# Routing inversion: token numbers carried as one bf16 code through the slot inversion and spread, decoded from the PSUM bits

A Trainium2 kernel in raw Bass, reviewed for correctness before it was run.

## The reference

~~~python
import numpy as np
import jax
import jax.numpy as jnp
def _softmax(x, axis=-1):
    return jax.nn.softmax(x, axis=axis)
def _gelu(x):
    return jax.nn.gelu(x, approximate=True)
def _silu(x):
    return jax.nn.silu(x)
def _sigmoid(x):
    return jax.nn.sigmoid(x)
def _layernorm(x, axis=-1, eps=1e-05):
    m = jnp.mean(x, axis=axis, keepdims=True)
    v = jnp.var(x, axis=axis, keepdims=True)
    return (x - m) / jnp.sqrt(v + eps)
def _scatter_add(tgt, idx, src, axis=0):
    return tgt.at[idx].add(src)
def _segment_sum(src, seg, n):
    return jax.ops.segment_sum(src, seg, n)
kernel_name = 'mk_cond_resid_d1_seqx_r2_3a38c0'
def setup_inputs(seed: int=0):
    np.random.seed(seed)
    _w = jnp.asarray
    def _rec_inputs():
        import jax
        import jax.numpy as jnp
        _rk = jax.random.key(seed)
        x = -0.0003929 + 0.9999 * jax.random.normal(jax.random.fold_in(_rk, 1), (8, 1024, 512), jnp.float32)
        _lenS = 1024 - jax.random.randint(jax.random.fold_in(_rk, 7), (8,), 0, max(1, 1024 // 4) + 1, jnp.int32)
        _lenS2 = 1024 - jax.random.randint(jax.random.fold_in(_rk, 8), (8,), 0, max(1, 1024 // 4) + 1, jnp.int32)
        itok_BxS_2_50255 = jax.random.randint(jax.random.fold_in(_rk, 11), (8, 1024), 2, 25128, jnp.int32)
        cond_1024 = -0.00920427 + 1.00102 * jax.random.normal(jax.random.fold_in(_rk, 12), (8, 512), jnp.float32)
        return (x, itok_BxS_2_50255, cond_1024)
    x, itok_BxS_2_50255, cond_1024 = _rec_inputs()
    def _L0_cond_setup():
        import jax, jax.numpy as jnp
        import numpy as np
        HASH_PRIME = 5099
        MIN_CAPACITY = 4
        key = jax.random.key(seed)
        ks = jax.random.split(key, 8)
        B, T, D, F, E = (8, 1024, 512, 1024, 16)
        return {'x': jax.random.normal(ks[0], (B, T, D), dtype=jnp.float32), 'token_ids': jax.random.randint(ks[1], (B, T), 0, 50257, dtype=jnp.int32), 'shift_state': jax.random.normal(ks[2], (B, D), dtype=jnp.float32), 'time_maa_k': jax.random.uniform(ks[3], (D,), dtype=jnp.float32), 'time_maa_r': jax.random.uniform(ks[4], (D,), dtype=jnp.float32), 'w_recept': jax.random.normal(ks[5], (D, D), dtype=jnp.float32) * 0.02, 'w_key': jax.random.normal(ks[6], (E, D, F), dtype=jnp.float32) * 0.02, 'w_value': jax.random.normal(ks[7], (E, F, D), dtype=jnp.float32) * 0.02}
    _L0_cond_all = _L0_cond_setup()
    _L0_cond_in = {k: v for k, v in _L0_cond_all.items() if k in ('time_maa_k', 'time_maa_r', 'w_recept', 'w_key', 'w_value')}
    del _L0_cond_all
    return {'x': x, 'itok_BxS_2_50255': itok_BxS_2_50255, 'cond_1024': cond_1024, 'L0_cond_time_maa_k': _L0_cond_in['time_maa_k'], 'L0_cond_time_maa_r': _L0_cond_in['time_maa_r'], 'L0_cond_w_recept': _L0_cond_in['w_recept'], 'L0_cond_w_key': _L0_cond_in['w_key'], 'L0_cond_w_value': _L0_cond_in['w_value']}
def reference(x, itok_BxS_2_50255, cond_1024, L0_cond_time_maa_k, L0_cond_time_maa_r, L0_cond_w_recept, L0_cond_w_key, L0_cond_w_value):
    import jax
    import jax.numpy as jnp
    def _L0_cond_ref(x, token_ids, shift_state, time_maa_k, time_maa_r, w_recept, w_key, w_value):
        import jax, jax.numpy as jnp
        import numpy as np
        HASH_PRIME = 5099
        MIN_CAPACITY = 4
        B, T, D = x.shape
        E = w_key.shape[0]
        N = B * T
        C = max(MIN_CAPACITY, N // E)
        xprev = jnp.concatenate([shift_state[:, None, :], x[:, :-1]], axis=1)
        dxprev = xprev - x
        xk = x + dxprev * time_maa_k
        xr = x + dxprev * time_maa_r
        e_idx = token_ids.reshape(N).astype(jnp.int32) * HASH_PRIME % E
        onehot = (e_idx[:, None] == jnp.arange(E, dtype=jnp.int32)[None, :]).astype(jnp.int32)
        pos = jnp.take_along_axis(jnp.cumsum(onehot, axis=0), e_idx[:, None], axis=1)[:, 0] - 1
        keep = pos < C
        slot = jnp.where(keep, e_idx * C + pos, E * C)
        xk_flat = xk.reshape(N, D)
        buf = jnp.zeros((E * C + 1, D), dtype=x.dtype).at[slot].set(xk_flat)
        expert_in = buf[:E * C].reshape(E, C, D)
        h = jnp.square(jax.nn.relu(jnp.einsum('ecd,edf->ecf', expert_in, w_key)))
        expert_out = jnp.einsum('ecf,efd->ecd', h, w_value)
        out_pad = jnp.concatenate([expert_out.reshape(E * C, D), jnp.zeros((1, D), dtype=x.dtype)], axis=0)
        y = out_pad[slot].reshape(B, T, D)
        r = jax.nn.sigmoid(jnp.einsum('btd,ed->bte', xr, w_recept))
        return r * y
    x = x + _L0_cond_ref(x, itok_BxS_2_50255, cond_1024, L0_cond_time_maa_k, L0_cond_time_maa_r, L0_cond_w_recept, L0_cond_w_key, L0_cond_w_value)
    return x
_drawn_inputs = setup_inputs
def setup_inputs(seed=0):
    import zlib
    import numpy as np
    out = dict(_drawn_inputs(seed))
    spreads = {}
    factors = {'cond_1024': 8.0, 'L0_cond_time_maa_r': 8.0, 'L0_cond_w_recept': 6.101}
    for name, (base, spread) in spreads.items():
        noise = np.random.default_rng([zlib.crc32(name.encode()), seed]).standard_normal(out[name].shape)
        drawn = base * np.exp(spread * noise) if base else spread * noise
        out[name] = jnp.asarray(drawn.astype(out[name].dtype))
    for name, factor in factors.items():
        out[name] = (out[name] * factor).astype(out[name].dtype)
    return out
~~~

## The kernel before

This version passed the check below.

Parts that the change does not touch are left out, as marked.

~~~python
import math
from contextlib import ExitStack
import concourse.bass as bass
from concourse import mybir
F32 = mybir.dt.float32
F32R = mybir.dt.float32r
BF16 = mybir.dt.bfloat16
I32 = mybir.dt.int32
ALU = mybir.AluOpType
ACT = mybir.ActivationFunctionType
AX_X = mybir.AxisListType.X
HASH_PRIME = 5099
P = 128
RAW_SLOTS = 3
H_SLOTS = 3
X_SLOTS = 3
BLOCK = 32
MIX_SLOTS = 5
WARM = 8
R_BANKS = 7
HALF = 256
JB = 2
def moe_token_shift(nc, x, pairs, xs_t, ids, maa_k, maa_r, w_recept_t, w_key, w_value, out, gates):
    B, T = ids.shape
    E, D, F = w_key.shape
    N = B * T
    C = N // E
    J = N // P
    ST = C // P
    A = N // P
    G = N // C
    Q = P // BLOCK
    DQ = D // Q
    SB = C // BLOCK
    GB = T // C
    JG = J // JB
    KD, KF = D // P, F // P
    assert E & (E - 1) == 0 and E * C == N and T & (T - 1) == 0 and T % J == 0 and T % C == 0
    assert D == 512 and F == 2 * D and ST == KD == Q == 4 and KF == 8 and G == 16
    assert DQ == KD * BLOCK
    unhash = pow(HASH_PRIME, -1, E)
    CHUNK = F
    FPC = CHUNK // D
    NCH = KD + KF // FPC
    N_CONST = 8
    PE_COUNT, PE_DROP, PE_INVERT, PE_SPREAD = 12, 22, 41, 44
    DVE_ROUTE = (6, 8, 14, 16, 18, 19, 24, 25, 26, 28, 29, 30, 32, 33, 34, 36, 37, 42, 45)
    FIRST_XK = (60, 61, 62, 63)
    FIRST_KEY = (46, 49, 52, 55)
    with ExitStack() as ctx:
        def sb(name, shape, dt):
            return ctx.enter_context(nc.sbuf_tensor(name, shape, dt))
        def psum(name):
            return ctx.enter_context(nc.psum_tensor(name, [P, 512], F32))
        def sem(name):
            return ctx.enter_context(nc.semaphore(name))
        ident = sb("ident", [P, P], F32)
        maar = sb("maar", [P, KD], F32)
        keep_r = sb("keep_r", [P, KD], F32)
        warm = sb("warm", [P, 512], BF16)
        maak = sb("maak", [P, KD], F32)
        sigmoid_table = sb("sigmoid_table", [P, 1], F32)
        mask = sb("mask", [P, A], F32)
        row_tok = sb("row_tok", [P, A], I32)
        row_pair = sb("row_pair", [P, E * SB], I32)
        raw = sb("raw", [P, RAW_SLOTS, CHUNK], F32)
        gate = sb("gate", [P, ST, D], F32)
        phase1_words = []
        with ExitStack() as phase1:
            def p1(name, shape, dt=F32):
                phase1_words.append(math.prod(shape[1:]))
                return phase1.enter_context(nc.sbuf_tensor(name, shape, dt))
            xT = p1("xT", [P, X_SLOTS, KD, 1 + C])
            wr_raw = p1("wr_raw", [P, KD, D])
            wr_hi = p1("wr_hi", [P, KD, D], F32R)
            wr_lo = p1("wr_lo", [P, KD, D], F32R)
            mix = p1("mix", [P, MIX_SLOTS, C])
            xr_hi = p1("xr_hi", [P, 2, KD, C], F32R)
            xr_lo = p1("xr_lo", [P, 2, KD, C], F32R)
        pair_odd = sb("pair_odd", [P, SB, 2 * DQ], F32)
        wv_hi = sb("wv_hi", [P, KF, D], F32R)
        wv_lo = sb("wv_lo", [P, KF, D], F32R)
        hid = sb("hid", [P, H_SLOTS, C], F32)
        h_hi = sb("h_hi", [P, KF, C], F32R)
        h_lo = sb("h_lo", [P, KF, C], F32R)
        sb("phase1_rest", [P, sum(phase1_words) - 4 * KF * C - H_SLOTS * C - SB * 2 * DQ], F32)
        with ExitStack() as routing:
            def rt(name, shape, dt=F32):
                return routing.enter_context(nc.sbuf_tensor(name, shape, dt))
            residue = rt("residue", [P, E], I32)
            residue_b = rt("residue_b", [P, E], BF16)
            segment = rt("segment", [P, E, J], BF16)
            onehot = rt("onehot", [P, E, J], BF16)
            cum = rt("cum", [P, E, J])
            prod = rt("prod", [P, E, J])
            tri = rt("tri", [P, P], BF16)
            ones = rt("ones", [P, P], BF16)
            totals = rt("totals", [P, E], BF16)
            drop_total = rt("drop_total", [P, 1], BF16)
            index_b = rt("index_b", [P, P, JB], BF16)
            index_j = rt("index_j", [P, J], BF16)
            oh_b = rt("oh_b", [P, JG, P, JB], BF16)
            oh_a = rt("oh_a", [P, JG, A, JB], BF16)
            oh_aw = rt("oh_aw", [P, JG, 2, A, JB], BF16)
            b_b = rt("b_b", [P, J], BF16)
            a_b = rt("a_b", [P, J], BF16)
            wide = {name: rt(name, [P, J], dt) for name, dt in (
                ("id_i", I32), ("id_low", I32), ("id_low_b", BF16), ("e_i", I32), ("e_f", F32),
                ("slot_keep", F32), ("within", F32), ("keep", F32), ("drop", F32), ("drop_cum", F32),
                ("drop_rank", F32), ("slot_drop", F32), ("slot_diff", F32), ("slot_i", I32),
                ("b_i", I32), ("a_i", I32), ("ones_j", F32))}
            slot_base = rt("slot_base", [P, E])
            off = rt("off", [P, E])
            filled = rt("filled", [P, E])
            empty = rt("empty", [P, E])
            empty_incl = rt("empty_incl", [P, E])
            empty_excl = rt("empty_excl", [P, E])
            lane = rt("lane", [P, 1])
            slot_pos = rt("slot_pos", [P, ST])
            select = rt("select", [P, Q, Q, BLOCK])
            lane_i = rt("lane_i", [P, 1], I32)
            quarter_i = rt("quarter_i", [P, 1], I32)
            quarter = rt("quarter", [P, 1])
            tok_j = rt("tok_j", [P, A])
            tok_f = rt("tok_f", [P, A])
        id_i = wide["id_i"][:, :]
        wk_hi = sb("wk_hi", [P, KD, F], F32R)
        wk_lo = sb("wk_lo", [P, KD, F], F32R)
        xrow = sb("xrow", [P, ST, D], F32)
        pair_even = sb("pair_even", [P, SB, 2 * DQ], F32)
        prev_t = sb("prev_t", [P, 2, C], F32)
        cur_t = sb("cur_t", [P, 2, C], F32)
        xk_hi = sb("xk_hi", [P, KD, C], F32R)
        xk_lo = sb("xk_lo", [P, KD, C], F32R)
        pair = [pair_even, pair_odd]
        acc = [psum(f"acc{i}") for i in range(R_BANKS)]
        rt_bank = psum("rt_bank")
        def r_bank(n):
            return acc[(n + (R_BANKS - G * ST % R_BANKS)) % R_BANKS]
        count_ps = rt_bank[:, 0:2 * E]
        drop_ps = rt_bank[:, 2 * E:2 * E + 1]
        inv_ps = rt_bank[:, P:P + 2 * A]
        tok_ps = rt_bank[:, 2 * P:2 * P + Q * A]
        s_ids = sem("s_ids")
        s_maar = sem("s_maar")
        s_warm = sem("s_warm")
        s_keep = sem("s_keep")
        s_x_half = sem("s_x_half")
        s_wr_half = sem("s_wr_half")
        s_diff = sem("s_diff")
        s_hi_half = sem("s_hi_half")
        s_maak = sem("s_maak")
        s_wrec = [sem(f"s_wrec{k}") for k in range(KD)]
        s_raw = [sem(f"s_raw{i}") for i in range(RAW_SLOTS)]
        s_x = [[sem(f"s_x{b}{k}") for k in range(KD)] for b in range(X_SLOTS)]
        s_store = [sem(f"s_store{t}") for t in range(ST)]
        s_cur = [sem(f"s_cur{t}") for t in range(ST)]
        s_pair = [sem(f"s_pair{b}") for b in range(2)]
        s_gat = [sem(f"s_gat{t}") for t in range(ST)]
        s_scat = [sem(f"s_scat{t}") for t in range(ST)]
        s_zero = sem("s_zero")
        s_ident = sem("s_ident")
        s_table = sem("s_table")
        s_const = sem("s_const")
        s_index = sem("s_index")
        s_route = sem("s_route")
        s_totals = sem("s_totals")
        s_drops = sem("s_drops")
        s_count = sem("s_count")
        s_oh = sem("s_oh")
        s_inv = sem("s_inv")
        s_tok = sem("s_tok")
        s_spread = sem("s_spread")
        s_rows = sem("s_rows")
        s_wrhi = sem("s_wrhi")
        s_wrlo = sem("s_wrlo")
        s_base = sem("s_base")
        s_mix = sem("s_mix")
        s_rhi = sem("s_rhi")
        s_rlo = sem("s_rlo")
        s_R = sem("s_R")
        s_chunk = sem("s_chunk")
        s_sig = sem("s_sig")
# ... lines 184 to 230 left out
                sp.dma_start(wr_raw[:, k, :], w_recept_t[k * P:(k + 1) * P, :]).then_inc(s_wrec[k], 16)
            for k in range(KD):
                load_group(1, k)
            sp.dma_start(id_i, ids.rearrange("b (q j) -> (b q) j", j=J)).then_inc(s_ids, 16)
            sp.dma_start(maak[:, :], maa_k[:, :]).then_inc(s_maak, 16)
            for n in range(RAW_SLOTS):
                load_weight(n)
            for k in range(KD):
                load_group(2, k)
            for g in range(G):
                if g + X_SLOTS < G:
                    for k in range(KD):
                        load_group(g + X_SLOTS, k)
                for c in range(KD):
                    if FIRST_KEY[c] // KD == g:
                        load_weight(RAW_SLOTS + c)
                store_gates(g)
            for n in range(RAW_SLOTS + KD, E * NCH):
                load_weight(n)
        @block.gpsimd
        def _(pool):
            small_ints = {"allow_small_or_imprecise_dtypes": True}
            pool.memset(warm[:, :], 0.0).then_inc(s_warm, 1)
            pool.memset(ident[:, :], 0.0).then_inc(s_zero, 1)
            pool.wait_ge(s_zero, 1)
            pool.affine_select(out=ident[:, :], in_=ident[:, :], compare_op=ALU.not_equal, fill=1.0,
                               base=0, pattern=[[-1, P]], channel_multiplier=1).then_inc(s_ident, 1)
            pool.iota(residue[:, :], [[unhash, E]], base=0, channel_multiplier=0).then_inc(s_table, 1)
            pool.wait_ge(s_maar, 16)
            pool.tensor_scalar(keep_r[:, :], maar[:, :], -1.0, 1.0, ALU.mult, ALU.add).then_inc(s_keep, 1)
            pool.memset(segment[:, :, :], 1.0).then_inc(s_zero, 1)
            pool.wait_ge(s_zero, 2)
            pool.memset(segment[:, :, 0:1], 0.0).then_inc(s_table, 1)
            pool.memset(tri[:, :], 1.0).then_inc(s_zero, 1)
            pool.memset(ones[:, :], 1.0).then_inc(s_const, 1)
            pool.wait_ge(s_zero, 3)
            pool.affine_select(out=tri[:, :], in_=tri[:, :], compare_op=ALU.is_gt, fill=0.0,
                               base=0, pattern=[[1, P]], channel_multiplier=-1).then_inc(s_const, 1)
            pool.iota(slot_base[:, :], [[C, E]], base=-1, channel_multiplier=0,
                      **small_ints).then_inc(s_const, 1)
            pool.memset(wide["ones_j"][:, :], 1.0).then_inc(s_const, 1)
            pool.iota(lane[:, :], [[0, 1]], base=0, channel_multiplier=1,
                      **small_ints).then_inc(s_const, 1)
            pool.iota(lane_i[:, :], [[0, 1]], base=0, channel_multiplier=1).then_inc(s_const, 1)
            pool.iota(slot_pos[:, :], [[P, ST]], base=0, channel_multiplier=1,
                      **small_ints).then_inc(s_const, 1)
            pool.iota(index_j[:, :], [[1, J]], base=0, channel_multiplier=0,
                      **small_ints).then_inc(s_const, 1)
            pool.iota(index_b[:, :, :], [[1, P], [0, JB]], base=0, channel_multiplier=0,
                      **small_ints).then_inc(s_index, 1)
            def gather(table, e, t, rows, dst, s):
                a = e * ST + t
                pool.indirect_dma_start(dst, None, table,
                                        bass.IndirectOffsetOnAxis(rows[:, a:a + 1], 0)).then_inc(s, 16)
            def gather_cur(e, t):
                if e > 0:
                    pool.wait_ge(s_scat[t], 16 * e)
                gather(x, e, t, row_tok, xrow[:, t, :], s_cur[t])
            def gather_gate(e, t):
                if e > 0:
                    pool.wait_ge(s_res, (e - 1) * ST + t + 1)
                gather(gates, e, t, row_tok, gate[:, t, :], s_gat[t])
            def gather_pairs(e):
                if e >= 2:
                    pool.wait_ge(s_block, 2 * KD * (e - 1))
                for i in range(SB):
                    a = e * SB + i
                    pool.indirect_dma_start(pair[e % 2][:, i, :], None, pairs,
                                            bass.IndirectOffsetOnAxis(row_pair[:, a:a + 1], 0)).then_inc(
                                                s_pair[e % 2], 16)
            def scatter(e, t):
                a = e * ST + t
                pool.wait_ge(s_res, e * ST + t + 1)
                pool.indirect_dma_start(out, bass.IndirectOffsetOnAxis(row_tok[:, a:a + 1], 0),
                                        xrow[:, t, :], None).then_inc(s_scat[t], 16)
            pool.wait_ge(s_rows, 1)
            gather_pairs(0)
            for t in range(ST):
                gather_cur(0, t)
            pool.wait_ge(s_mix, G * KD)
            gather_pairs(1)
            for t in range(ST):
                pool.wait_ge(s_store[t], 16 * G)
            for t in range(ST):
                gather_gate(0, t)
            for e in range(E):
                if e + 2 < E:
                    gather_pairs(e + 2)
                for t in range(ST):
# ... lines 320 to 429 left out
        def _(dve):
# ... lines 431 to 439 left out
            def over(w, n):
                return w.unsqueeze(1).to_broadcast([P, n, w.shape[1]])
            def by_group(w, n):
                return w.rearrange("p (g i) -> p g i", i=JB).unsqueeze(2).to_broadcast(
                    [P, w.shape[1] // JB, n, JB])
            def each_group(w, n):
                return w.unsqueeze(1).to_broadcast([P, n, w.shape[1], JB])
            def by_slots(w):
                return w[:, :, :].rearrange("p e j -> p j e")
            def routing():
                dve.wait_ge(s_table, 1)
                step(dve.tensor_scalar(residue[:, :], residue[:, :], E - 1, None, ALU.bitwise_and))
                step(dve.tensor_copy(residue_b[:, :], residue[:, :]), False)
                dve.wait_ge(s_ids, 16)
                step(dve.tensor_scalar(v["id_low"], v["id_i"], E - 1, None, ALU.bitwise_and))
                step(dve.tensor_copy(v["id_low_b"], v["id_low"]))
                step(dve.tensor_tensor(onehot[:, :, :], over(v["id_low_b"], E), over_j(residue_b),
                                       ALU.is_equal))
                yield
                dve.wait_ge(s_table, 2)
                dve.wait_ge(s_const, N_CONST)
                step(dve.tensor_tensor_scan(cum[:, :, :].rearrange("p e j -> p (e j)"),
                                            segment[:, :, :].rearrange("p e j -> p (e j)"),
                                            onehot[:, :, :].rearrange("p e j -> p (e j)"), 0.0,
                                            ALU.mult, ALU.add))
                dve.tensor_copy(totals[:, :], cum[:, :, J - 1]).then_inc(s_totals, 1)
                step(dve.tensor_scalar(v["e_i"], v["id_low"], HASH_PRIME % E, None, ALU.mult))
                step(dve.tensor_scalar(v["e_i"], v["e_i"], E - 1, None, ALU.bitwise_and))
                step(dve.tensor_copy(v["e_f"], v["e_i"]), False)
                yield
                dve.wait_ge(s_count, 1)
                step(dve.tensor_tensor(off[:, :], count_ps[:, 0:E], slot_base[:, :], ALU.add), False)
                step(dve.tensor_scalar(filled[:, :], count_ps[:, E:2 * E], float(C), None, ALU.min))
                step(dve.tensor_tensor(cum[:, :, :], cum[:, :, :], over_j(off), ALU.add), False)
                step(dve.tensor_scalar(empty[:, :], filled[:, :], -1.0, float(C), ALU.mult, ALU.add))
                yield
                step(dve.tensor_tensor(prod[:, :, :], cum[:, :, :], onehot[:, :, :], ALU.mult), False)
                step(dve.tensor_tensor_scan(empty_incl[:, :], v["ones_j"][:, 0:E], empty[:, :], 0.0,
                                            ALU.mult, ALU.add))
                yield
                step(dve.tensor_reduce(v["slot_keep"], by_slots(prod), AX_X, ALU.add), False)
                step(dve.tensor_tensor(empty_excl[:, :], empty_incl[:, :], empty[:, :], ALU.subtract))
                yield
                step(dve.scalar_tensor_tensor(v["within"], v["e_f"], -float(C), v["slot_keep"],
                                              ALU.mult, ALU.add))
                step(dve.tensor_scalar(v["drop"], v["within"], float(C), None, ALU.is_ge))
                step(dve.tensor_tensor_scan(v["drop_cum"], v["ones_j"], v["drop"], 0.0, ALU.mult,
                                            ALU.add))
                dve.tensor_copy(drop_total[:, :], v["drop_cum"][:, J - 1:J]).then_inc(s_drops, 1)
                step(dve.tensor_scalar(v["keep"], v["within"], float(C), None, ALU.is_lt), False)
                yield
                dve.wait_ge(s_count, 2)
                step(dve.tensor_scalar(v["drop_rank"], v["drop_cum"], drop_ps[:, 0:1], -1.0,
                                       ALU.add, ALU.add))
                step(dve.tensor_tensor(prod[:, :, :], over(v["drop_rank"], E), over_j(empty_excl),
                                       ALU.is_ge))
                yield
                step(dve.tensor_tensor(prod[:, :, :], prod[:, :, :], over_j(filled), ALU.mult))
                yield
                step(dve.tensor_reduce(v["slot_drop"], by_slots(prod), AX_X, ALU.add))
                yield
                step(dve.tensor_tensor(v["slot_drop"], v["slot_drop"], v["drop_rank"], ALU.add))
                step(dve.tensor_tensor(v["slot_diff"], v["slot_keep"], v["slot_drop"], ALU.subtract))
                step(dve.tensor_tensor(v["slot_diff"], v["slot_diff"], v["keep"], ALU.mult))
                step(dve.tensor_tensor(v["slot_i"], v["slot_diff"], v["slot_drop"], ALU.add))
                step(dve.tensor_scalar(v["a_i"], v["slot_i"], P.bit_length() - 1, None,
                                       ALU.logical_shift_right), False)
                step(dve.tensor_scalar(v["b_i"], v["slot_i"], P - 1, None, ALU.bitwise_and))
                step(dve.tensor_copy(a_b[:, :], v["a_i"]), False)
                step(dve.tensor_copy(b_b[:, :], v["b_i"]))
                yield
                dve.wait_ge(s_index, 1)
                for q in range(4):
                    js = slice(q * J // 4, (q + 1) * J // 4)
                    gs = slice(q * JG // 4, (q + 1) * JG // 4)
                    step(dve.tensor_tensor(oh_b[:, gs, :, :], by_group(b_b[:, js], P),
                                           each_group(index_b[:, :, :], JG // 4), ALU.is_equal), q == 3)
                    yield
                step(dve.tensor_tensor(oh_a[:, :, :, :], by_group(a_b[:, :], A),
                                       each_group(index_b[:, 0:A, :], JG), ALU.is_equal))
                yield
                step(dve.tensor_scalar(oh_aw[:, :, 0, :, :], oh_a[:, :, :, :], lane[:, 0:1], None,
                                       ALU.mult), False)
                yield
                dve.tensor_tensor(oh_aw[:, :, 1, :, :], oh_a[:, :, :, :], by_group(index_j[:, :], A),
                                  ALU.mult).then_inc(s_oh, 1)
                step(dve.tensor_tensor(mask[:, :].rearrange("p (e t) -> p e t", t=ST),
                                       slot_pos[:, :].unsqueeze(1).to_broadcast([P, E, ST]),
                                       filled[:, :].unsqueeze(2).to_broadcast([P, E, ST]), ALU.is_lt),
                     False)
                yield
                dve.wait_ge(s_ident, 1)
                step(dve.tensor_copy(select[:, :, :, :],
                                     ident[:, :].rearrange("p (b r) -> p b r", b=Q).unsqueeze(2)
                                     .to_broadcast([P, Q, Q, BLOCK])), False)
                dve.wait_ge(s_inv, 1)
                step(dve.tensor_copy(tok_j[:, :], inv_ps[:, A:2 * A]))
                dve.scalar_tensor_tensor(tok_f[:, :], inv_ps[:, 0:A], float(J), tok_j[:, :],
                                         ALU.mult, ALU.add).then_inc(s_tok, 1)
                dve.wait_ge(s_tok, 1)
                step(dve.tensor_copy(row_tok[:, :], tok_f[:, :]))
                step(dve.tensor_scalar(quarter_i[:, :], lane_i[:, :], BLOCK.bit_length() - 1, None,
                                       ALU.logical_shift_right))
                step(dve.tensor_copy(quarter[:, :], quarter_i[:, :]))
                yield
                dve.wait_ge(s_spread, 1)
                dve.tensor_scalar(row_pair[:, :].rearrange("p (a b) -> p b a", b=Q),
                                  tok_ps[:, :].rearrange("p (b a) -> p b a", b=Q), float(Q),
                                  quarter[:, 0:1], ALU.mult, ALU.add).then_inc(s_rows, 1)
                yield
            def mix_xr(g, k):
                n = g * KD + k
                slot = mix[:, n % MIX_SLOTS, :]
                dve.wait_ge(s_base, n)
                dve.scalar_tensor_tensor(slot, xT[:, g % X_SLOTS, k, 0:C], maar[:, k:k + 1], slot,
                                         ALU.mult, ALU.add).then_inc(s_mix, 1)
            def split_xr(n):
                g, k = divmod(n, KD)
                dve.wait_ge(s_rhi, n)
                dve.tensor_tensor(xr_lo[:, g % 2, k, :], mix[:, n % MIX_SLOTS, :],
                                  xr_hi[:, g % 2, k, :].bitcast(F32), ALU.subtract).then_inc(s_rlo, 1)
            def split_weight(n):
                dve.wait_ge(s_whi, n + 1)
                dve.tensor_tensor(weight_dst(n, wk_lo, wv_lo), raw[:, n % RAW_SLOTS, :],
                                  weight_dst(n, wk_hi, wv_hi).bitcast(F32), ALU.subtract).then_inc(s_wlo, 1)
            def mix_xk(e, c):
                n = e * KD + c
                prev, cur = prev_t[:, c % 2, :], cur_t[:, c % 2, :]
                if c == 0:
                    dve.wait_ge(s_pair[e % 2], 16 * SB * (e // 2 + 1))
                if n >= 2:
                    dve.wait_ge(s_xlo, n - 1)
                for half, dst in enumerate((prev, cur)):
                    first = half * DQ + c * BLOCK
                    dve.transpose(dst.rearrange("p (s r) -> p s r", r=BLOCK),
                                  pair[e % 2][:, :, first:first + BLOCK]).then_inc(s_block, 1)
                dve.wait_ge(s_block, 2 * n + 2)
                dve.tensor_tensor(prev, prev, cur, ALU.subtract).then_inc(s_xdiff, 1)
                dve.wait_ge(s_xdiff, n + 1)
                dve.scalar_tensor_tensor(prev, prev, maak[:, c:c + 1], cur,
                                         ALU.mult, ALU.add).then_inc(s_xk, 1)
            def split_xk(e, k):
                dve.wait_ge(s_xhi, e * KD + k + 1)
                dve.tensor_tensor(xk_lo[:, k, :], prev_t[:, k % 2, :], xk_hi[:, k, :].bitcast(F32),
                                  ALU.subtract).then_inc(s_xlo, 1)
            def square(n):
                dve.wait_ge(s_relu, n + 1)
                h = hid[:, n % H_SLOTS, :]
                dve.tensor_tensor(h, h, h, ALU.mult).then_inc(s_sq, 1)
            def split_hidden(n):
                dve.wait_ge(s_hhi, n + 1)
                dve.tensor_tensor(h_lo[:, n % KF, :], hid[:, n % H_SLOTS, :],
                                  h_hi[:, n % KF, :].bitcast(F32), ALU.subtract).then_inc(s_hlo, 1)
            def result(e, t):
                n = e * ST + t
# ... lines 595 to 597 left out
                dve.scalar_tensor_tensor(gate[:, t, :], acc[t][:, :], mask[:, n:n + 1], gate[:, t, :],
                                         ALU.mult, ALU.mult).then_inc(s_y, 1)
                dve.wait_ge(s_y, n + 1)
                dve.tensor_tensor(xrow[:, t, :], gate[:, t, :], xrow[:, t, :], ALU.add).then_inc(s_res, 1)
            def first_xr():
                halves = (slice(0, HALF), slice(HALF, C))
                here = [xT[:, 0, 0, 1 + h.start:1 + h.stop] for h in halves]
                for i, h in enumerate(halves):
                    dve.wait_ge((s_x_half, s_x[0][0])[i], 16)
                    dve.tensor_tensor(mix[:, 0, h], xT[:, 0, 0, h], here[i], ALU.subtract).then_inc(s_diff, 1)
                dve.wait_ge(s_maar, 16)
                for i, h in enumerate(halves):
                    dve.wait_ge(s_diff, i + 1)
                    dve.scalar_tensor_tensor(xr_hi[:, 0, 0, h], mix[:, 0, h], maar[:, 0:1], here[i],
                                             ALU.mult, ALU.add).then_inc(s_hi_half, 1)
                dve.wait_ge(s_wrhi, 1)
                dve.tensor_tensor(wr_lo[:, 0, :], wr_raw[:, 0, :], wr_hi[:, 0, :].bitcast(F32),
                                  ALU.subtract).then_inc(s_wrlo, 1)
                dve.wait_ge(s_hi_half, 2)
                dve.scalar_tensor_tensor(mix[:, 0, :], mix[:, 0, :], maar[:, 0:1], xT[:, 0, 0, 1:1 + C],
                                         ALU.mult, ALU.add).then_inc(s_mix, 1)
                dve.wait_ge(s_mix, 1)
                dve.tensor_tensor(xr_lo[:, 0, 0, :], mix[:, 0, :], xr_hi[:, 0, 0, :].bitcast(F32),
                                  ALU.subtract).then_inc(s_rlo, 1)
            route = routing()
            first_xr()
            mixed = 1
            for r in range(1 - KD, G * KD):
# ... lines 626 to 629 left out
                if r < 0:
                    dve.wait_ge(s_wrhi, n + 1)
                    dve.tensor_tensor(wr_lo[:, n, :], wr_raw[:, n, :], wr_hi[:, n, :].bitcast(F32),
                                      ALU.subtract).then_inc(s_wrlo, 1)
                if n < G * KD:
                    split_xr(n)
# ... lines 636 to 683 left out
        def _(pe):
            def triple(bank, hi, lo, m_hi, m_lo, first, last):
                pe.matmul(bank[:, :], hi, m_hi, start=first, stop=False)
                pe.matmul(bank[:, :], hi, m_lo, start=False, stop=False)
                return pe.matmul(bank[:, :], lo, m_hi, start=False, stop=last)
            def warm_up():
                pe.wait_ge(s_warm, 1)
                for i in range(WARM):
                    pe.matmul(acc[0][:, :], warm[:, 0:P], warm[:, :], start=True, stop=True)
            def first_receptance(k):
# ... lines 694 to 696 left out
                for t in range(ST):
                    if k == 0 and t % 2 == 0:
                        pe.wait_ge(s_hi_half, 1 + t // 2)
                    pe.matmul(r_bank(t)[:, :], xr_hi[:, 0, k, t * P:(t + 1) * P], wr_hi[:, k, :],
                              start=(k == 0), stop=False)
                pe.wait_ge(s_wrlo, k + 1)
                for t in range(ST):
                    pe.matmul(r_bank(t)[:, :], xr_hi[:, 0, k, t * P:(t + 1) * P], wr_lo[:, k, :],
                              start=False, stop=False)
                pe.wait_ge(s_rlo, k + 1)
                for t in range(ST):
                    mm = pe.matmul(r_bank(t)[:, :], xr_lo[:, 0, k, t * P:(t + 1) * P], wr_hi[:, k, :],
                                   start=False, stop=False)
                mm.then_inc(s_chunk, 1)
            def receptance(g, k):
                pe.wait_ge(s_rlo, g * KD + k + 1)
                if g == 0:
                    pe.wait_ge(s_wrlo, k + 1)
                for t in range(ST):
                    n = g * ST + t
                    if k == 0 and n >= R_BANKS:
                        pe.wait_ge(s_sig, n - R_BANKS + 1)
                    rows = slice(t * P, (t + 1) * P)
                    mm = triple(r_bank(n), xr_hi[:, g % 2, k, rows], xr_lo[:, g % 2, k, rows],
                                wr_hi[:, k, :], wr_lo[:, k, :], k == 0, k == KD - 1)
                    if k == KD - 1:
                        mm.then_inc(s_R, 1)
                    elif t == ST - 1:
                        mm.then_inc(s_chunk, 1)
            def count():
                pe.wait_ge(s_totals, 1)
                pe.matmul(count_ps[:, 0:E], tri[:, :], totals[:, :], start=True, stop=True)
                pe.matmul(count_ps[:, E:2 * E], ones[:, :], totals[:, :], start=True,
                          stop=True).then_inc(s_count, 1)
            def count_drops():
                pe.wait_ge(s_drops, 1)
                pe.matmul(drop_ps[:, 0:1], tri[:, :], drop_total[:, :], start=True,
                          stop=True).then_inc(s_count, 1)
            def invert():
                pe.wait_ge(s_oh, 1)
                for j in range(J):
                    jg, i = divmod(j, JB)
                    mm = pe.matmul(inv_ps[:, 0:2 * A], oh_b[:, jg, :, i],
                                   oh_aw[:, jg, :, :, i].rearrange("p h a -> p (h a)"),
                                   start=(j == 0), stop=(j == J - 1))
                mm.then_inc(s_inv, 1)
            def spread():
                pe.wait_ge(s_tok, 1)
                for b in range(Q):
                    mm = pe.matmul(tok_ps[:, b * A:(b + 1) * A],
                                   select[:, b, :, :].rearrange("p q r -> p (q r)"), tok_f[:, :],
                                   start=True, stop=True)
                mm.then_inc(s_spread, 1)
            def up(e, m):
                n = e * KF + m
                if m >= 4:
                    pe.wait_ge(s_relu, n - 3)
                elif e == 0:
                    pe.wait_ge(s_sig, G * ST - R_BANKS + m + 1)
                else:
                    pe.wait_ge(s_y, (e - 1) * ST + m + 1)
                cols = slice(m * P, (m + 1) * P)
                for k in range(KD):
                    if m == 0:
                        pe.wait_ge(s_wlo, e * NCH + k + 1)
                        pe.wait_ge(s_xlo, e * KD + k + 1)
                    mm = triple(acc[m % 4], wk_hi[:, k, cols], wk_lo[:, k, cols], xk_hi[:, k, :],
                                xk_lo[:, k, :], k == 0, k == KD - 1)
                mm.then_inc(s_U, 1)
            def down(e, t):
                pe.wait_ge(s_relu, e * KF + 5 + t)
                rows = slice(t * P, (t + 1) * P)
                for k in range(KF):
                    if t == 0:
                        if k % FPC == 0:
                            pe.wait_ge(s_wlo, e * NCH + KD + k // FPC + 1)
                        pe.wait_ge(s_hlo, e * KF + k + 1)
                    mm = triple(acc[t], h_hi[:, k, rows], h_lo[:, k, rows], wv_hi[:, k, :], wv_lo[:, k, :],
                                k == 0, k == KF - 1)
                mm.then_inc(s_D, 1)
            warm_up()
            for g in range(G):
                for k in range(KD):
                    if g == 0 and k < KD - 1:
                        first_receptance(k)
                    else:
                        receptance(g, k)
                    for part, at in ((count, PE_COUNT), (count_drops, PE_DROP),
                                     (invert, PE_INVERT), (spread, PE_SPREAD)):
                        if g * KD + k == at:
                            part()
            for e in range(E):
# ... lines 789 to 792 left out
def kernel(**inputs):
# ... lines 794 to 800 left out
    B, T, D = x.shape
    E, _, F = w_key.shape
    xs = _np.concatenate([cond[:, None, :], x], axis=1)
    q, c, r = P // BLOCK, D // P, BLOCK
    arrays = {
        "x": _np.ascontiguousarray(x).reshape(B * T, D),
# ... lines 807 to 818 left out
    }
    nc = _bacc.Bacc("TRN2", target_bir_lowering=False, num_devices=1)
    args = [nc.dram_tensor(name, a.shape, _mybir.dt.from_np(a.dtype), kind="ExternalInput").ap()
            for name, a in arrays.items()]
    out = nc.dram_tensor("out", (B * T, D), _mybir.dt.float32, kind="ExternalOutput").ap()
    gates = nc.dram_tensor("gates", (B * T, D), _mybir.dt.float32, kind="Internal").ap()
# ... lines 825 to 828 left out
~~~

## The change

The change replaces the two-column inversion (lane and index within lane) by a single column. Each token number is packed into the exponent and top six mantissa bits of a positive float, which bf16 holds exactly. One-hot matmuls move that code into slot order and then across the quarters. VectorE recovers the integer by shifting the fp32 bits right and removing a base, which halves the inversion's moving columns and makes the spread matmul bf16.

~~~diff
--- before.py
+++ after.py
@@ -41,9 +41,12 @@
     unhash = pow(HASH_PRIME, -1, E)
     CHUNK = F
     FPC = CHUNK // D
     NCH = KD + KF // FPC
-    N_CONST = 8
+    N_CONST = 7
+    CODE_SHIFT = 23 - (J.bit_length() - 1)
+    CODE_BASE = (127 - P // 2 + 6) * J
+    assert J == 64
     PE_COUNT, PE_DROP, PE_INVERT, PE_SPREAD = 12, 22, 41, 44
     DVE_ROUTE = (6, 8, 14, 16, 18, 19, 24, 25, 26, 28, 29, 30, 32, 33, 34, 36, 37, 42, 45)
     FIRST_XK = (60, 61, 62, 63)
     FIRST_KEY = (46, 49, 52, 55)
@@ -97,12 +100,16 @@
             ones = rt("ones", [P, P], BF16)
             totals = rt("totals", [P, E], BF16)
             drop_total = rt("drop_total", [P, 1], BF16)
             index_b = rt("index_b", [P, P, JB], BF16)
-            index_j = rt("index_j", [P, J], BF16)
+            code_i = rt("code_i", [P, J], I32)
+            code_b = rt("code_b", [P, J], BF16)
+            slot_code = rt("slot_code", [P, A], BF16)
+            slot_bits = rt("slot_bits", [P, A], I32)
+            pair_bits = rt("pair_bits", [P, Q * A], I32)
             oh_b = rt("oh_b", [P, JG, P, JB], BF16)
             oh_a = rt("oh_a", [P, JG, A, JB], BF16)
-            oh_aw = rt("oh_aw", [P, JG, 2, A, JB], BF16)
+            oh_aw = rt("oh_aw", [P, JG, A, JB], BF16)
             b_b = rt("b_b", [P, J], BF16)
             a_b = rt("a_b", [P, J], BF16)
             wide = {name: rt(name, [P, J], dt) for name, dt in (
                 ("id_i", I32), ("id_low", I32), ("id_low_b", BF16), ("e_i", I32), ("e_f", F32),
@@ -114,16 +121,13 @@
             filled = rt("filled", [P, E])
             empty = rt("empty", [P, E])
             empty_incl = rt("empty_incl", [P, E])
             empty_excl = rt("empty_excl", [P, E])
-            lane = rt("lane", [P, 1])
             slot_pos = rt("slot_pos", [P, ST])
-            select = rt("select", [P, Q, Q, BLOCK])
+            select = rt("select", [P, Q, Q, BLOCK], BF16)
             lane_i = rt("lane_i", [P, 1], I32)
             quarter_i = rt("quarter_i", [P, 1], I32)
             quarter = rt("quarter", [P, 1])
-            tok_j = rt("tok_j", [P, A])
-            tok_f = rt("tok_f", [P, A])
         id_i = wide["id_i"][:, :]
         wk_hi = sb("wk_hi", [P, KD, F], F32R)
         wk_lo = sb("wk_lo", [P, KD, F], F32R)
         xrow = sb("xrow", [P, ST, D], F32)
@@ -138,9 +142,9 @@
         def r_bank(n):
             return acc[(n + (R_BANKS - G * ST % R_BANKS)) % R_BANKS]
         count_ps = rt_bank[:, 0:2 * E]
         drop_ps = rt_bank[:, 2 * E:2 * E + 1]
-        inv_ps = rt_bank[:, P:P + 2 * A]
+        inv_ps = rt_bank[:, P:P + A]
         tok_ps = rt_bank[:, 2 * P:2 * P + Q * A]
         s_ids = sem("s_ids")
         s_maar = sem("s_maar")
         s_warm = sem("s_warm")
@@ -268,15 +272,12 @@
                                base=0, pattern=[[1, P]], channel_multiplier=-1).then_inc(s_const, 1)
             pool.iota(slot_base[:, :], [[C, E]], base=-1, channel_multiplier=0,
                       **small_ints).then_inc(s_const, 1)
             pool.memset(wide["ones_j"][:, :], 1.0).then_inc(s_const, 1)
-            pool.iota(lane[:, :], [[0, 1]], base=0, channel_multiplier=1,
-                      **small_ints).then_inc(s_const, 1)
             pool.iota(lane_i[:, :], [[0, 1]], base=0, channel_multiplier=1).then_inc(s_const, 1)
             pool.iota(slot_pos[:, :], [[P, ST]], base=0, channel_multiplier=1,
                       **small_ints).then_inc(s_const, 1)
-            pool.iota(index_j[:, :], [[1, J]], base=0, channel_multiplier=0,
-                      **small_ints).then_inc(s_const, 1)
+            pool.iota(code_i[:, :], [[1, J]], base=CODE_BASE, channel_multiplier=J).then_inc(s_const, 1)
             pool.iota(index_b[:, :, :], [[1, P], [0, JB]], base=0, channel_multiplier=0,
                       **small_ints).then_inc(s_index, 1)
             def gather(table, e, t, rows, dst, s):
                 a = e * ST + t
@@ -517,12 +518,13 @@
                     yield
                 step(dve.tensor_tensor(oh_a[:, :, :, :], by_group(a_b[:, :], A),
                                        each_group(index_b[:, 0:A, :], JG), ALU.is_equal))
                 yield
-                step(dve.tensor_scalar(oh_aw[:, :, 0, :, :], oh_a[:, :, :, :], lane[:, 0:1], None,
-                                       ALU.mult), False)
-                yield
-                dve.tensor_tensor(oh_aw[:, :, 1, :, :], oh_a[:, :, :, :], by_group(index_j[:, :], A),
+                step(dve.tensor_scalar(code_i[:, :], code_i[:, :], CODE_SHIFT, None,
+                                       ALU.logical_shift_left))
+                step(dve.tensor_copy(code_b[:, :], code_i[:, :].bitcast(F32)))
+                yield
+                dve.tensor_tensor(oh_aw[:, :, :, :], oh_a[:, :, :, :], by_group(code_b[:, :], A),
                                   ALU.mult).then_inc(s_oh, 1)
                 step(dve.tensor_tensor(mask[:, :].rearrange("p (e t) -> p e t", t=ST),
                                        slot_pos[:, :].unsqueeze(1).to_broadcast([P, E, ST]),
                                        filled[:, :].unsqueeze(2).to_broadcast([P, E, ST]), ALU.is_lt),
@@ -532,20 +534,22 @@
                 step(dve.tensor_copy(select[:, :, :, :],
                                      ident[:, :].rearrange("p (b r) -> p b r", b=Q).unsqueeze(2)
                                      .to_broadcast([P, Q, Q, BLOCK])), False)
                 dve.wait_ge(s_inv, 1)
-                step(dve.tensor_copy(tok_j[:, :], inv_ps[:, A:2 * A]))
-                dve.scalar_tensor_tensor(tok_f[:, :], inv_ps[:, 0:A], float(J), tok_j[:, :],
-                                         ALU.mult, ALU.add).then_inc(s_tok, 1)
-                dve.wait_ge(s_tok, 1)
-                step(dve.tensor_copy(row_tok[:, :], tok_f[:, :]))
+                dve.tensor_copy(slot_code[:, :], inv_ps[:, :]).then_inc(s_tok, 1)
+                step(dve.tensor_scalar(slot_bits[:, :], inv_ps[:, :].bitcast(I32), CODE_SHIFT, None,
+                                       ALU.logical_shift_right))
+                step(dve.tensor_scalar(row_tok[:, :], slot_bits[:, :], CODE_BASE, None, ALU.subtract))
                 step(dve.tensor_scalar(quarter_i[:, :], lane_i[:, :], BLOCK.bit_length() - 1, None,
                                        ALU.logical_shift_right))
-                step(dve.tensor_copy(quarter[:, :], quarter_i[:, :]))
+                step(dve.tensor_scalar(quarter[:, :], quarter_i[:, :], float(-CODE_BASE * Q), None,
+                                       ALU.add))
                 yield
                 dve.wait_ge(s_spread, 1)
+                step(dve.tensor_scalar(pair_bits[:, :], tok_ps[:, :].bitcast(I32), CODE_SHIFT, None,
+                                       ALU.logical_shift_right))
                 dve.tensor_scalar(row_pair[:, :].rearrange("p (a b) -> p b a", b=Q),
-                                  tok_ps[:, :].rearrange("p (b a) -> p b a", b=Q), float(Q),
+                                  pair_bits[:, :].rearrange("p (b a) -> p b a", b=Q), float(Q),
                                   quarter[:, 0:1], ALU.mult, ALU.add).then_inc(s_rows, 1)
                 yield
             def mix_xr(g, k):
                 n = g * KD + k
@@ -735,17 +739,16 @@
             def invert():
                 pe.wait_ge(s_oh, 1)
                 for j in range(J):
                     jg, i = divmod(j, JB)
-                    mm = pe.matmul(inv_ps[:, 0:2 * A], oh_b[:, jg, :, i],
-                                   oh_aw[:, jg, :, :, i].rearrange("p h a -> p (h a)"),
+                    mm = pe.matmul(inv_ps[:, :], oh_b[:, jg, :, i], oh_aw[:, jg, :, i],
                                    start=(j == 0), stop=(j == J - 1))
                 mm.then_inc(s_inv, 1)
             def spread():
                 pe.wait_ge(s_tok, 1)
                 for b in range(Q):
                     mm = pe.matmul(tok_ps[:, b * A:(b + 1) * A],
-                                   select[:, b, :, :].rearrange("p q r -> p (q r)"), tok_f[:, :],
+                                   select[:, b, :, :].rearrange("p q r -> p (q r)"), slot_code[:, :],
                                    start=True, stop=True)
                 mm.then_inc(s_spread, 1)
             def up(e, m):
                 n = e * KF + m
~~~

## The check

The check is the build for the chip, then a run in the instruction-level simulator with its race detector on. The run must end, and the outputs must be finite and agree with the reference within bounds. The ways it can end:

A. it passes
B. a data race: two accesses to the same memory (SBUF, PSUM or DRAM) that nothing orders, a PSUM bank conflict among them
C. a semaphore race: a wait that different increments can meet, or an increment or clear that is not ordered with a wait and can change what the wait sees
D. deadlock or hang: instructions wait on each other for ever, whether the build finds the cycle, the simulator stops, or the run times out
E. NaN or inf turns up in an output or on the way
F. wrong values: finite, but they differ from the reference by more than the check allows
G. a read of memory that was never written or still holds another tile's data, or an access out of bounds
H. the build refuses the kernel: no space, an operand or instruction that the hardware rules do not allow, or a check of the builder such as low-precision accumulation
I. the chip stops the program with an error

## The review, before the run

**Encoding.** J = 64 gives `CODE_SHIFT` = 17 and `CODE_BASE` = 69·64 = 4416. `code_i` runs from 4416 to 4416 + 8191 = 12607. Shifted left by 17, the largest value is about 1.65e9, below 2^31. Read as fp32, the exponent field is 69 + p (69 to 196) and the mantissa is j/64, so every value is finite and normal. Six mantissa bits fit in bf16, so `code_b` is exact.

**Inversion and spread.** Kept tokens plus dropped tokens placed in empty slots form a permutation of the N = E·C slots. Each `inv_ps` element is therefore one code plus zeros, which is exact. An unfilled slot would decode to −4416, but none exists. `select` holds 0 or 1, so the bf16 spread is exact too.

**Decode.** `row_tok` is bits − 4416. `row_pair` is 4·bits + (quarter − 17664) = 4·tok + quarter. The largest intermediate is about 50,428, exact in fp32. Integer immediates in arithmetic operations already occur in `HASH_PRIME % E`.

**Constants.** `s_const` is now raised by ones, tri, slot_base, ones_j, lane_i, slot_pos and code_i. That is 7, matching `N_CONST = 7`. `code_i` is first read after that wait.

**Generator.** There are still 19 yields against 19 entries in `DVE_ROUTE`. The `s_inv` segment runs at r = 42 and the `s_spread` segment at r = 45. No wait lacks an increment.

**SBUF overlay.** The routing area shrinks. The new small tensors lie about 13.5 to 15.3 KB in, under `wk_hi[:, 3, :]`. That slice is due at step 55, well after the DVE segment at 45 and the spread at 44. `xrow` and `pair_even` are gathered after `s_rows`, which the last routing instruction raises.

**`select` before `s_tok`.** No wait that covers the `select` copy now stands between it and the `slot_code` copy. The old code relied on in-order VectorE completion in the same way, for the first half of `oh_aw` under `s_oh`.

**PSUM bank `rt_bank`.** This place deserves the least trust. `inv_ps` is columns 128–191 and `tok_ps` is columns 256–511 of the same bank, on all four quadrants. Before, the `s_tok` increment sat on the last reader of `inv_ps`, so `spread()` could not write until VectorE had left the bank.

Now `dve.tensor_copy(slot_code[:, :], inv_ps[:, :]).then_inc(s_tok, 1)` raises it first. The next instruction, `dve.tensor_scalar(slot_bits[:, :], inv_ps[:, :].bitcast(I32), ...)`, reads the bank again. TensorE's `pe.wait_ge(s_tok, 1)` lets its four writes go without waiting for that read. The bytes are disjoint, but the Trainium skill's PSUM page says two engines on one bank and quadrant collide at any address and must be ordered per bank.

Other orderings could close this:
- `receptance(11, 0)` waits for `s_rlo` ≥ 45. The loop bounds imply n = r + KD, so that split runs at r = 40, before the read at r = 42.
- It also waits for `s_sig` ≥ 41 at t = 3. The ScalarE path to that sigmoid may depend on a later `mix_xr`. If xr is mixed two or more chunks ahead, the needed mix can precede the r = 42 segment. That code is not shown, so this does not close the hole.

In time, TensorE has three receptance steps between `invert` and `spread`, so real overlap is unlikely. A detector that works by ordering would still report it, and one that compares only bytes or times would not. Values should be right either way.

**Build rules.** The I32 view of PSUM, int32 input with an fp32 pointer scalar, and the stride-2 moving operand all look legal.

Chances: A 0.43, B 0.45, C 0.01, D 0.01, E 0.01, F 0.03, G 0.02, H 0.03, I 0.01.

Forecast: B

## The result

The version failed with a data race.

~~~text
PsumBankConflict: PSUM bank conflict (core 0): PE WRITE(rt_bank) and the earlier DVE READ(rt_bank) both use PSUM bank 7, partitions 0-31, and nothing orders them: the earlier instruction is DVE instruction #150 and engine PE is only synchronized with DVE instructions through #149. Two engines may not access one 2048-byte PSUM bank within the same 32-partition quadrant at the same time, reads included and whether or not their bytes overlap (here partitions 0-127 on DVE and 0-127 on PE): the bank is one single-ported RAM per partition and the hardware does not arbitrate. On trn2 the NEFF runs to completion and NRT reports TRAINIUM_NC_ERROR_TYPE_PSUM_COLLISION (NRT_EXEC_COMPLETED_WITH_ERR, code 1004), a colliding read can return corrupted data and a colliding Activation or DVE write is mostly dropped; measured for every pairing of a PE write, an Activation read or write and a DVE read or write in one block, clean across quadrants and across banks. Order the two with a semaphore wait, or put them on different banks. (neuron-cc's scheduler fences such pairs, in a pass concourse does not run; Tile serializes the accesses to each PSUM bank.)
Prior Instruction I-4111 : DVE TensorScalarPtr out=[dt.int32@slot_bits_set:[[64, 128], [1, 64]]] in=[dt.int32@rt_bank_set+128:[[512, 128], [1, 64]], 17] op0=AluOpType.logical_shift_right reverse0=False op1=AluOpType.bypass reverse1=False apply_transpose=False is_tensor_scalar_addr=False is_scalar_tensor_tensor=False is_tensor_tensor_scan=False negate_second_output=False  update:S[s_route]++1
Current Instruction I-6651 :  PE Matmult wait:S[s_tok]>=1 out=[dt.float32@rt_bank_set+256:[[512, 128], [1, 64]]] in=[dt.bfloat16@slot_code_set:[[64, 128], [1, 64]], dt.bfloat16@select_set:[[512, 128], [1, 128]]] start_tensor_calc=True stop_tensor_calc=True tile_size=(128, 128) tile_position=(0, 0) 
~~~

## The repair

A later version passed the same check. Against the failing version:

~~~diff
--- before.py
+++ after.py
@@ -529,21 +529,22 @@
                                        slot_pos[:, :].unsqueeze(1).to_broadcast([P, E, ST]),
                                        filled[:, :].unsqueeze(2).to_broadcast([P, E, ST]), ALU.is_lt),
                      False)
                 yield
                 dve.wait_ge(s_ident, 1)
                 step(dve.tensor_copy(select[:, :, :, :],
                                      ident[:, :].rearrange("p (b r) -> p b r", b=Q).unsqueeze(2)
                                      .to_broadcast([P, Q, Q, BLOCK])), False)
                 dve.wait_ge(s_inv, 1)
+                step(dve.tensor_scalar(slot_bits[:, :], inv_ps[:, :].bitcast(I32), CODE_SHIFT, None,
+                                       ALU.logical_shift_right), False)
                 dve.tensor_copy(slot_code[:, :], inv_ps[:, :]).then_inc(s_tok, 1)
-                step(dve.tensor_scalar(slot_bits[:, :], inv_ps[:, :].bitcast(I32), CODE_SHIFT, None,
-                                       ALU.logical_shift_right))
+                dve.wait_ge(s_tok, 1)
                 step(dve.tensor_scalar(row_tok[:, :], slot_bits[:, :], CODE_BASE, None, ALU.subtract))
                 step(dve.tensor_scalar(quarter_i[:, :], lane_i[:, :], BLOCK.bit_length() - 1, None,
                                        ALU.logical_shift_right))
                 step(dve.tensor_scalar(quarter[:, :], quarter_i[:, :], float(-CODE_BASE * Q), None,
                                        ALU.add))
                 yield
                 dve.wait_ge(s_spread, 1)
                 step(dve.tensor_scalar(pair_bits[:, :], tok_ps[:, :].bitcast(I32), CODE_SHIFT, None,
                                        ALU.logical_shift_right))
~~~

## Why

**The fault.** `inv_ps` is `rt_bank[:, P:P + A]`, columns 128 to 191, and `tok_ps` is `rt_bank[:, 2 * P:2 * P + Q * A]`, columns 256 to 511. Both lie in one 2 KiB bank, on all 128 partitions. TensorE may start writing `tok_ps` only when VectorE has finished reading `inv_ps`. In the code shown, the edge meant for that is `pe.wait_ge(s_tok, 1)` in `spread()`.

In the version that passed, VectorE read `inv_ps` twice. The first read was `dve.tensor_copy(tok_j[:, :], inv_ps[:, A:2 * A])`. The second was the `scalar_tensor_tensor` into `tok_f`, and that last reader carried `.then_inc(s_tok, 1)`. `s_tok` therefore meant two things: the operand of `spread()` is ready, and VectorE is out of the bank.

The change kept two reads of the bank but put the signal on the first:

- `dve.tensor_copy(slot_code[:, :], inv_ps[:, :]).then_inc(s_tok, 1)`
- `step(dve.tensor_scalar(slot_bits[:, :], inv_ps[:, :].bitcast(I32), CODE_SHIFT, None, ALU.logical_shift_right))`

The second read raises only `s_route`, as the message prints, and `spread()` does not wait on it.

**How the message arises.** The prior instruction is the shift into `slot_bits`, reading `rt_bank` at +128, DVE instruction #150. TensorE is ordered after VectorE only through #149. In code order the instruction just before the shift is the `slot_code` copy, which fits #149, though the message does not name it. The current instruction writes 64 columns at +256 and waits for `s_tok` ≥ 1. Offset 256 is `b * A` = 0 past `2 * P`, so it is the `b == 0` matmul of `spread()`. The bytes are disjoint, but bank and quadrants are the same.

The receptance steps between `invert` and `spread` supply no edge either. Under the loop bounds, the split that `receptance(11, 0)` needs (`s_rlo` ≥ 45) comes at r = 40. The yields, counted against `DVE_ROUTE`, put the `s_inv` segment at 42. The line that uses `DVE_ROUTE` is among those left out. The message states the outcome: nothing orders the pair.

**The repair.** It moves the `slot_bits` shift ahead of the `slot_code` copy. The last read of `inv_ps` carries `s_tok` again, so the unchanged wait in `spread()` now covers both reads. This order alone removes the conflict. It is a cure, since the write now really waits for the last read to complete, and no check was avoided.

The shift is now called with `False`, as `step` is elsewhere when no wait of its own seems wanted (its body is left out). The new `dve.wait_ge(s_tok, 1)` stands in for that wait: it holds `row_tok` until `slot_bits` is written. It guards an SBUF read-after-write inside VectorE and plays no part in the bank conflict.

The encoding, the decode constants, `N_CONST` and the SBUF layout are the same in the failing and the repaired version. The latter passed, so none of them was at fault.

**Not settled.** The failing run stopped at the conflict, so it does not show whether its output would have been right. It also does not show how far apart in time the read and the write were.

## On a chip

It could do harm: the Trainium skill's PSUM page reports that a TensorE write overlapping a VectorE read of one bank and quadrant raises an error status and can corrupt the read, disjoint columns included, which here would put wrong rows into `row_tok`. Three receptance steps lie between `invert` and `spread`, so a real overlap may be rare, but by the message nothing orders the two, and no chip run is shown.

## The review in hindsight

The forecast was right. The deciding step compared what `s_tok` covered before and after: "Before, the `s_tok` increment sat on the last reader of `inv_ps`", and now `slot_code` raises it first while "The next instruction" reads the bank again. That second read and the first of the "four writes" of `spread()` are the two instructions the tool named, and the message states the same per-bank rule, "whether or not their bytes overlap".

The weak point is the confidence, with A at 0.43 against B at 0.45. Among the doubts it printed were that a detector might be "one that compares only bytes or times", and that "real overlap is unlikely". Distance in time is not an order, and the list of endings already counts a PSUM bank conflict among accesses that nothing orders, so neither was a strong reason to expect a pass.

The other candidate order, through `s_sig` and the sigmoid path, was left open because its lines are not shown. That was a fair reason for some doubt. The checks of encoding, constants and overlay are borne out by the repaired version, which keeps them all.

## What to carry to other kernels

When a semaphore increment moves to an earlier instruction, list everything the old one vouched for, including that the engine had left a PSUM bank, and not only the value the waiter reads. If several instructions of one engine read a bank that another engine will write next, put the signal on the last of them or on a later compute instruction of that engine; readers on a further engine must be ordered before the write too. Judge this by bank and 32-partition quadrant: disjoint columns do not separate two engines, and neither does work that merely takes time in between.
